# A change to a kernel

A Trainium2 kernel in raw Bass. Each change is traced through the code before it is run; then its result is given, and at the end why.

## The inputs

The reference program's inputs, by name, type and shape:

~~~text
x: float32 [2, 256, 512]
ctx_4096: float32 [2, 512, 512]
L0_attn_Wq: float32 [512, 512]
L0_attn_Wk: float32 [512, 128]
L0_attn_Wv: float32 [512, 128]
L0_attn_Wo: float32 [512, 512]
L0_xattn_Wq: float32 [512, 512]
L0_xattn_bq: float32 [512]
L0_xattn_Wk: float32 [512, 512]
L0_xattn_bk: float32 [512]
L0_ffn_w_gate: float32 [1376, 512]
L0_ffn_w_up: float32 [1376, 512]
L0_ffn_w_down: float32 [512, 1376]
~~~

## The kernel

This version passes the check below. Parts that the changes do not touch are left out, as marked.

~~~python
from contextlib import ExitStack
import numpy as np
import concourse.bass as bass
from concourse import mybir
F32 = mybir.dt.float32
F32R = mybir.dt.float32r
F16 = mybir.dt.float16
BF16 = mybir.dt.bfloat16
ALU = mybir.AluOpType
ACT = mybir.ActivationFunctionType
AX = mybir.AxisListType
P = 128
B, T, D = 2, 256, 512
TT = B * T // P
KD = D // P
HEADS, KV, DH = 32, 8, 16
GROUP = HEADS // KV
NG = B * KV
CTX = 512
PT = CTX // P
INNER = 1376
IT = 11
LAST = INNER - (IT - 1) * P
QK = (HEADS + KV) * DH
QKV = QK + KV * DH
SLOT = 4 * DH
MASKED = -1.0e30
EPS = 1e-5
ROUND = 1.5 * 2.0 ** 23
INTER_SCALE = 1.0 / 16
def inner_rows(it):
    return P if it < IT - 1 else LAST
def decoder_layer(nc, x_d, ctx_d, ctxT_d, wqkv_d, wo_d, xwq_d, xwk_d, bq_d, bk_d,
                  gate_d, up_d, down_d, ident_d, mask_d, rope_d, out_d):
    stack = ExitStack()
    with stack:
        def sb(name, shape, dt=F32, where=stack):
            return where.enter_context(nc.sbuf_tensor(name, shape, dt))
        def sem(name):
            return stack.enter_context(nc.semaphore(name))
# ... lines 41 to 44 left out
        wo = sb("wo", [P, KD, D])
        xwq = sb("xwq", [P, KD, D])
# ... lines 47 to 50 left out
        up_q = sb("up_q", [P, KD, INNER], BF16)
        ident = sb("ident", [P, P])
        identb = sb("identb", [P, P], BF16)
        maskb = sb("maskb", [P, P], BF16)
# ... lines 55 to 58 left out
        ubc = sb("ubc", [P, D])
        bqk = sb("bqk", [P, 2, KD])
        bkbc = sb("bkbc", [P, KD, P])
# ... lines 62 to 76 left out
        part = sb("part", [P, 3, 5])
# ... lines 78 to 114 left out
        ps = stack.enter_context(nc.psum_tensor("ps", [P, 8, D], F32))
# ... lines 116 to 118 left out
        const_in, xw_in, wo_in, raw_in = (
            sem("const_in"), sem("xw_in"), sem("wo_in"), sem("raw_in"))
# ... lines 121 to 123 left out
        consts_set, bkbc_set, stack_set = sem("consts_set"), sem("bkbc_set"), sem("stack_set")
        dot_ready, neground_set = sem("dot_ready"), sem("neground_set")
        var_ready, rstd_ready, xn_ready = sem("var_ready"), sem("rstd_ready"), sem("xn_ready")
        xnT_ps, xnT_sb = sem("xnT_ps"), sem("xnT_sb")
        qkv_ps, rope_read, roped_ready, v_sb = (
            sem("qkv_ps"), sem("rope_read"), sem("roped_ready"), sem("v_sb"))
        hi_ready, lo_ready = sem("hi_ready"), sem("lo_ready")
        stT_ps, stT_act, stT_dve = sem("stT_ps"), sem("stT_act"), sem("stT_dve")
        side_full = [sem(f"side_full{s}") for s in range(4)]
        side_read = [sem(f"side_read{s}") for s in range(4)]
        column_ps, column_read = sem("column_ps"), sem("column_read")
        v_act = sem("v_act")
        u_ps, u_sb = sem("u_ps"), sem("u_sb")
        smax_ps, max_done, mT_ps, m_sb = sem("smax_ps"), sem("max_done"), sem("mT_ps"), sem("m_sb")
        sT_ps, exp_done, causal_done = sem("sT_ps"), sem("exp_done"), sem("causal_done")
        pv_ps, pv_sb, oT_ps, norm_done = sem("pv_ps"), sem("pv_sb"), sem("oT_ps"), sem("norm_done")
        abs_done, inv_ready, pool_whole, dve_whole, tern_ready = (
            sem("abs_done"), sem("inv_ready"), sem("pool_whole"), sem("dve_whole"), sem("tern_ready"))
        tot_ready, dve_step = sem("tot_ready"), sem("dve_step")
# ... lines 143 to 146 left out
        down_ps, out_ready = sem("down_ps"), sem("out_ready")
        def bank(n, width=D):
            return ps[:, n, 0:width]
        TILE_BANK = (0, 5, 6, 7)
        def qkv_bank(t):
            return ps[:, 1 + 2 * (t % 2):3 + 2 * (t % 2), :].rearrange("p a b -> p (a b)")
        NST = 5
        def st_bank(s):
            return 5 + s % 3
        def st_evacuated(eng, s):
            if s >= 2 * NST:
                wait_side_read(eng, "st", s)
                return
            if s % 2 == 0:
                eng.wait_ge(stT_act, s // 2 + 1)
            else:
                eng.wait_ge(stT_dve, s // 2 + 1)
        def st_target(s):
            t, n = divmod(s, NST)
            if n < KV // 2:
                return qsT[t // 2][:, 4 * n:4 * n + 4, (t % 2) * P:(t % 2 + 1) * P]
            return ksT[:, 0:4, t * P:(t + 1) * P]
        def group(i):
            b, g = divmod(i, KV)
            return b, g, g // 2, 64 * (g % 2)
        def chunks(w):
            if w < 2:
                return [(P, k * INNER, INNER) for k in range(KD)]
            quarter = (IT - 1) * D // 4
            return [(P, k * quarter, quarter) for k in range(4)] + [(LAST, (IT - 1) * D, D)]
        def tern_target(w):
            return [gate_q[:, :, :].rearrange("p a b -> p (a b)"),
                    up_q[:, :, :].rearrange("p a b -> p (a b)"), down_q][w]
        CH = [0, 4, 8, 13]
        POOL_CHUNKS = [(0, 0), (0, 1), (1, 1)]
        DVE_CHUNKS = [(w, c) for w in range(3) for c in range(len(chunks(w))) if (w, c) not in POOL_CHUNKS]
        def wait_whole(eng, w, c):
            if (w, c) in POOL_CHUNKS:
                eng.wait_ge(pool_whole, POOL_CHUNKS.index((w, c)) + 1)
            else:
                eng.wait_ge(dve_whole, DVE_CHUNKS.index((w, c)) + 1)
        def norm_no(layer, t):
            return t if layer == 0 else TT + 4 * (t // 2) + 2 * (layer - 1) + t % 2
        BESIDE = [
            ([("pq", 2)], [], [("a", 0, 0), ("part", 0)]),
            ([("rot", 2, 0), ("pk", 2), ("hi", 2, 0)], [], [("pq", 3), ("lo", 2, 0), ("rot", 2, 1), ("hi", 2, 1)]),
            ([("st", 10), ("rot", 3, 0), ("hi", 3, 0)], [],
             [("pk", 3), ("lo", 2, 1), ("lo", 3, 0), ("whole", 0, 0)]),
            ([("rot", 3, 1), ("hi", 3, 1), ("st", 11)], [("st", 12)],
             [("a", 0, 1), ("lo", 3, 1), ("whole", 0, 1), ("tern", 0, 0), ("whole", 0, 2)]),
            ([("st", 13), ("tern", 0, 1)], [("st", 14)], [("a", 1, 0), ("tern", 0, 2), ("whole", 0, 3)]),
            ([("st", 15), ("tern", 0, 3)], [("st", 16)], [("a", 1, 1)]),
            ([("st", 17)], [("st", 18)], [("a", 2, 0)]),
            ([("st", 19), ("abs", 1, 0)], [], [("a", 2, 1), ("abs", 1, 1)]),
            ([("abs", 1, 2)], [], [("a", 3, 0), ("abs", 1, 3)]),
            ([], [], [("a", 3, 1), ("part", 1)]),
            ([], [], [("c",), ("whole", 1, 0), ("whole", 1, 1)]),
            ([("tern", 1, 0)], [], [("cc", 0), ("whole", 1, 2), ("whole", 1, 3), ("tern", 1, 1)]),
            ([("cc", 1), ("tern", 1, 2)], [], [("wo", 0), ("tern", 1, 3)]),
            ([("wo", 1)], [], [("n2", 0)]),
            ([("xT", 1, 0), ("n2", 1)], [], [("xT", 1, 1), ("abs", 2, 0)]),
            ([("g", 0, 0), ("abs", 2, 1)], [], [("g", 0, 1), ("abs", 2, 2), ("abs", 2, 3), ("abs", 2, 4)]),
            ([("xs", 0), ("part", 2)], [], [("xs", 1)]),
# ... lines 210 to 214 left out
        AFTER = [("cc", 3), ("wo", 2),
                 ("ffn", 0), ("wo", 3), ("n2", 2), ("ffn", 1), ("xT", 1, 2), ("n2", 3), ("ffn", 2), ("xT", 1, 3),
                 ("g", 1, 0), ("g", 1, 1), ("ffn", 3), ("xs", 2), ("xs", 3), ("ffn", 4), ("xpT", 2), ("ffn", 5),
                 ("xo", 2), ("xpT", 3), ("ffn", 6), ("n3", 2), ("xo", 3), ("ffn", 7), ("n3", 3), ("xT", 2, 2),
                 ("ffn", 8), ("xT", 2, 3)] + [("ffn", n) for n in range(9, 2 * IT + 1)]
        COLUMN_AT = {2: ("sum", 0), 10: ("sum", 1), 11: ("dot",), 17: ("sum", 2)}
        ST_ON_ACT = (12, 14, 16, 18)
        UP_LOADS, CTX_LOAD, DOWN_LOADS = {3: (0, 1), 4: (2, 3)}, 8, {10: (0, 1), 11: (2, 3)}
        COLUMNS = sorted(COLUMN_AT)
        def column():
            return ps[:, 2, T:T + 1]
        def column_no(piece):
            return [COLUMN_AT[n] for n in COLUMNS].index(piece) + 1
        def beside(it, slot):
            return BESIDE[it][slot]
        in_bank = ("pq", "pk", "st", "a", "c", "cc", "wo", "xT", "g", "xs", "xpT", "xo")
        SIDE_BANKS = (6, 7, 0, 1)
        side_at, used = {}, [0] * len(SIDE_BANKS)
        def take_banks(pieces, turns):
            for n, piece in enumerate([p for p in pieces if p[0] in in_bank]):
                s = turns[n % len(turns)]
                side_at[piece] = (s, used[s])
                used[s] += 1
        take_banks([p for it in range(NG) for slot in range(3) for p in beside(it, slot)] + beside(NG, 0), (0,))
        take_banks(beside(NG, 1) + beside(NG, 2) + [p for it in range(NG + 1, NG + 4) for slot in range(3)
                                                    for p in beside(it, slot)], (2, 3, 0))
        take_banks(AFTER, (1, 0))
        proj_place = up_q[:, :, :].rearrange("p a b -> p (a b)").bitcast(F32)
        def proj(t):
            return proj_place[:, (t % 2) * QK:(t % 2 + 1) * QK]
        def side_bank(*piece):
            return ps[:, SIDE_BANKS[side_at[piece][0]], :]
        def wait_side(eng, *piece):
            s, n = side_at[piece]
            eng.wait_ge(side_full[s], n + 1)
        def wait_side_read(eng, *piece):
            s, n = side_at[piece]
            eng.wait_ge(side_read[s], n + 1)
        def side_done(*piece):
            return side_read[side_at[piece][0]]
        def whole(eng, unit, w, c):
            if ((w, c) in POOL_CHUNKS) != (unit is nc.gpsimd):
                return
            eng.wait_ge(inv_ready, w + 1)
            rows, at, n = chunks(w)[c]
            v = raw[0:rows, at:at + n]
            unit.tensor_scalar(v, v, inv[0:rows, w:w + 1], ROUND, ALU.mult, ALU.add
                               ).then_inc(pool_whole if unit is nc.gpsimd else dve_whole, 1)
# ... lines 263 to 265 left out
            def load_x(t):
                b, q = divmod(t, 2)
                sp.dma_start(x[:, t, :], x_d[b, q * P:(q + 1) * P, :]).then_inc(x_in[t], 16)
# ... lines 269 to 280 left out
            def load_context(b):
                sp.dma_start(ctxT[b][:, :, :], ctxT_d[b].rearrange("(k p) n -> p k n", p=P)
                             ).then_inc(ctxT_in[b], 16)
                sp.dma_start(ctx_n[b][:, :, :], ctx_d[b].rearrange("(k p) n -> p k n", p=P)
                             ).then_inc(ctx_in[b], 16)
            def place_maxima(i):
                b, g, gp, base = group(i)
                sp.wait_ge(m_sb, i + 1)
                sp.wait_ge(smax_ps, i + 1)
                for q in range(2):
                    sp.dma_start(qsT[b][base:base + 1, 4 * gp:4 * gp + 4, q * P:(q + 1) * P].bitcast(F32),
                                 mT[GROUP * q:GROUP * q + GROUP, i % 2, :].bitcast(F32)
                                 ).then_inc(m_placed[i % 2], 16)
# ... lines 294 to 327 left out
            def root(n):
                pool.wait_ge(var_ready, n + 1)
                nc.gpsimd.tensor_tensor(rstd[:, n % 2:n % 2 + 1], veps[:, n % 2:n % 2 + 1],
                                        neghalf[:, :], ALU.pow).then_inc(rstd_ready, 1)
# ... lines 332 to 347 left out
            def side(pieces):
                for piece in pieces:
                    if piece[0] == "whole":
                        whole(pool, nc.gpsimd, *piece[1:])
                    if piece[0] in ("wo", "xo"):
                        root(norm_no(1 if piece[0] == "wo" else 2, piece[1]))
# ... lines 354 to 367 left out
        def _(act):
# ... lines 369 to 372 left out
            def tile_T(t):
                act.wait_ge(xnT_ps, t + 1)
                nc.scalar.copy(xnT[:, :, t * P:(t + 1) * P],
                               bank(TILE_BANK[t]).rearrange("p (k q) -> p k q", k=KD)).then_inc(xnT_sb, 1)
            def heads_high(t, e):
                act.wait_ge(roped_ready, 2 * t + e + 1)
                if t >= 2:
                    act.wait_ge(stT_ps, NST * (t - 1))
                else:
                    act.wait_ge(stack_set, 4)
                r = roped[:, t % 2, :].rearrange("p (h d) -> p h d", d=DH)
                s = stk[:, t % 2, :, :, :].bitcast(F32R)
                if e == 0:
                    nc.scalar.copy(s[:, 0:HEADS, 1:3, :],
                                   r[:, 0:HEADS, :].unsqueeze(2).broadcast_to([P, HEADS, 2, DH])
                                   ).then_inc(hi_ready, 1)
                else:
                    nc.scalar.copy(s[:, HEADS:, 1:4:2, :],
                                   r[:, HEADS:, :].unsqueeze(2).broadcast_to([P, KV, 2, DH])
                                   ).then_inc(hi_ready, 1)
            def stacks(t):
                for s in range(NST * t, NST * t + NST):
                    if s % 2 == 0:
                        act.wait_ge(stT_ps, s + 1)
                        nc.scalar.copy(st_target(s), bank(st_bank(s)).rearrange("p (a q) -> p a q", a=4)
                                       ).then_inc(stT_act, 1)
            def sum_abs(w, c):
                rows, at, n = chunks(w)[c]
                if c == 0:
                    act.wait_ge(raw_in, 16 * [1, 1 + KD, 2 + 2 * KD][w])
                    if w == 1:
                        act.wait_ge(rope_read, 2 * TT)
                nc.scalar.activation(tern_target(w)[0:rows, at:at + n], raw[0:rows, at:at + n], ACT.Abs,
                                     accum_out=part[0:rows, w, c:c + 1]).then_inc(abs_done, 1)
            def ternary(w, c):
                rows, at, n = chunks(w)[c]
                wait_whole(act, w, c)
                act.wait_ge(abs_done, CH[w + 1])
                act.wait_ge(neground_set, 1)
                nc.scalar.activation(tern_target(w)[0:rows, at:at + n], raw[0:rows, at:at + n], ACT.Sign,
                                     bias=neground[0:rows, :]).then_inc(tern_ready, 1)
            def xattn_prob(t):
                act.wait_ge(xnb_ready, t + 1)
                if t >= 2:
                    wait_side(act, "xpT", t - 2)
                nc.scalar.activation(xprob[:, t % 2, :], side_bank("xs", t), ACT.Exp, bias=xnb[:, t:t + 1],
                                     scale=D ** -0.5, accum_out=xsum[:, t:t + 1]).then_inc(side_done("xs", t), 1)
            def ffn_gate(n):
                it = n % IT
                r = inner_rows(it)
                act.wait_ge(gate_ps, n + 1)
                if n >= 2:
                    act.wait_ge(inter_ready, n - 1)
                nc.scalar.mul(gate_s[0:r, n % 2, :], ps[0:r, 0 + n % 2, 0:T], INTER_SCALE).then_inc(gate_sb, 1)
            def ffn_high(n):
                r = inner_rows(n % IT)
                act.wait_ge(inter_ready, n + 1)
                if n >= 3:
                    act.wait_ge(down_ps, n - 2)
                nc.scalar.copy(in_hi[0:r, n % 3, :], inter[0:r, n % 2, :]).then_inc(in_hi_ready, 1)
            def side(pieces):
                for piece in pieces:
# ... lines 435 to 437 left out
                    if kind == "a":
                        m, half = arg
                        nc.scalar.copy(amat[:, m, half * T:(half + 1) * T], side_bank(*piece)[:, 0:T]
                                       ).then_inc(side_done(*piece), 1)
                    elif kind == "pq":
                        wait_side(act, *piece)
                        nc.scalar.copy(proj(arg[0])[:, 0:D], side_bank(*piece)).then_inc(side_done(*piece), 1)
                    elif kind == "pk":
                        wait_side(act, *piece)
                        nc.scalar.copy(vaug[:, arg[0], :, 0:DH], side_bank(*piece)[:, KV * DH:2 * KV * DH].rearrange(
                            "p (h d) -> p h d", h=KV)).then_inc(v_act, 1)
                        nc.scalar.copy(proj(arg[0])[:, D:QK], side_bank(*piece)[:, 0:KV * DH]
                                       ).then_inc(side_done(*piece), 1)
                    elif kind == "hi":
                        heads_high(*arg)
                    elif kind == "st" and arg[0] in ST_ON_ACT:
                        wait_side(act, *piece)
                        nc.scalar.copy(st_target(arg[0]), side_bank(*piece).rearrange("p (a q) -> p a q", a=4)
                                       ).then_inc(side_done(*piece), 1)
                    elif kind == "abs":
                        sum_abs(*arg)
                    elif kind == "tern":
                        ternary(*arg)
                    elif kind == "cc":
                        nc.scalar.copy(ctx_cols[:, :, arg[0] * P:(arg[0] + 1) * P],
                                       side_bank(*piece).rearrange("p (k q) -> p k q", k=KD)
                                       ).then_inc(side_done(*piece), 1)
                    elif kind == "xT":
                        layer, t = arg
                        wait_side(act, *piece)
                        src = side_bank(*piece).rearrange("p (k q) -> p k q", k=KD)
                        if layer == 1:
                            nc.scalar.copy(xnT[:, :, t * P:(t + 1) * P], src).then_inc(side_done(*piece), 1)
                        else:
                            nc.scalar.copy(h_hi[:, :, t * P:(t + 1) * P], src).then_inc(hT_hi, 1)
                    elif kind == "g":
                        b, half = arg
                        for j in range(2):
                            m = 2 * half + j
                            ins = nc.scalar.activation(gT[:, m, b * T:(b + 1) * T],
                                                       side_bank(*piece)[:, j * T:(j + 1) * T],
                                                       ACT.Identity, bias=cvec[:, m:m + 1])
                        ins.then_inc(side_done(*piece), 1)
                    elif kind == "xs":
                        xattn_prob(arg[0])
                    elif kind == "xpT":
                        t = arg[0]
                        if t >= 2:
                            wait_side(act, "xo", t - 2)
                        nc.scalar.copy(xprobT[:, t % 2, :, :], side_bank(*piece).rearrange("p (k q) -> p k q", k=PT)
                                       ).then_inc(side_done(*piece), 1)
                    elif kind == "ffn":
                        if arg[0] < B * IT:
                            ffn_gate(arg[0])
                            ffn_high(arg[0])
            act.wait_ge(consts_set, 3)
            nc.scalar.mul(neground[:, :], neghalf[:, :], 2.0 * ROUND).then_inc(neground_set, 1)
            tile_T(0)
            tile_T(1)
            heads_high(0, 0)
            tile_T(2)
            heads_high(0, 1)
            tile_T(3)
            sum_abs(0, 0)
            heads_high(1, 0)
            heads_high(1, 1)
            sum_abs(0, 1)
            stacks(0)
            stacks(1)
            act.wait_ge(u_ps, 1)
            nc.scalar.copy(ubc[:, :], bank(0)).then_inc(u_sb, 1)
            sum_abs(0, 2)
            sum_abs(0, 3)
            for it in range(NG + 4):
                i = it - 2
                if 0 <= i < NG:
                    act.wait_ge(sT_ps, i + 1)
                    if i >= 2:
                        act.wait_ge(pv_ps, i - 1)
# ... lines 517 to 520 left out
                if 0 <= i < NG:
                    act.wait_ge(pv_ps, i + 1)
                    if i >= 2:
                        act.wait_ge(oT_ps, i - 1)
                    nc.scalar.copy(oT[:, i % 2, :], bank(7, T)).then_inc(pv_sb, 1)
                side(beside(it, 2))
            side(AFTER)
        @block.vector
        def _(dve):
            steps = [0]
            def link(ins):
                steps[0] += 1
                ins.then_inc(dve_step, 1)
                dve.wait_ge(dve_step, steps[0])
            def tile_of(n):
                return n if n < TT else 2 * ((n - TT) // 4) + n % 2
            def stats(n):
                s = n % 2
                link(nc.vector.bn_stats(stat[:, s, :], x[:, tile_of(n), :]))
                link(nc.vector.bn_aggr(mv[:, s, :], stat[:, s, :]))
                if n >= 2:
                    dve.wait_ge(rstd_ready, n - 1)
                nc.vector.tensor_scalar(veps[:, s:s + 1], mv[:, s, 1:2], EPS, None, ALU.add).then_inc(var_ready, 1)
            def normalise(n, transposed):
                s = n % 2
                dve.wait_ge(rstd_ready, n + 1)
                transposed()
                nc.vector.tensor_scalar(xn[:, s, :], x[:, tile_of(n), :], mv[:, s, 0:1], rstd[:, s:s + 1],
                                        ALU.subtract, ALU.mult).then_inc(xn_ready, 1)
            def rotate(t, e):
                lo, hi = (0, HEADS) if e == 0 else (HEADS, HEADS + KV)
                nh = hi - lo
                if t < 2:
                    dve.wait_ge(qkv_ps, 2 * t + e + 1)
                    src = qkv_bank(t)[:, lo * DH:]
                else:
                    name = ("pq" if e == 0 else "pk", t)
                    wait_side_read(dve, *name)
                    src = proj(t)[:, lo * DH:hi * DH]
                    dve.wait_ge(hi_ready, 2 * (t - 2) + e + 1)
                to = roped[:, t % 2, lo * DH:hi * DH]
                tmp = rope_tmp[:, lo * DH:hi * DH]
                halves = src[:, 0:nh * DH].rearrange("p (h e d) -> p h e d", e=2, d=DH // 2)
                cos = rope[:, t % 2, 0, :].unsqueeze(1).broadcast_to([P, nh, DH])
                nc.vector.tensor_tensor(to.rearrange("p (h d) -> p h d", d=DH),
                                        src[:, 0:nh * DH].rearrange("p (h d) -> p h d", d=DH), cos, ALU.mult)
                if e == 1 and t < 2:
                    nc.vector.tensor_copy(vaug[:, t, :, 0:DH], src[:, nh * DH:nh * DH + KV * DH].rearrange(
                        "p (h d) -> p h d", h=KV)).then_inc(v_sb, 1)
                for half in range(2):
                    sin = rope[:, t % 2, 1, half * 8:half * 8 + 8].unsqueeze(1).broadcast_to([P, nh, DH // 2])
                    ins = nc.vector.tensor_tensor(tmp.rearrange("p (h e d) -> p h e d", e=2, d=DH // 2)[:, :, half, :],
                                                  halves[:, :, 1 - half, :], sin, ALU.mult)
                ins.then_inc(rope_read, 1)
                dve.wait_ge(rope_read, 2 * t + e + 1)
                nc.vector.tensor_tensor(to, to, tmp, ALU.add).then_inc(roped_ready, 1)
            def heads_low(t, e):
                dve.wait_ge(hi_ready, 2 * t + e + 1)
                r = roped[:, t % 2, :].rearrange("p (h d) -> p h d", d=DH)
                s = stk[:, t % 2, :, :, :]
                w = s.bitcast(F32R)
                if e == 0:
                    nc.vector.tensor_tensor(w[:, 0:HEADS, 3, :], r[:, 0:HEADS, :], s[:, 0:HEADS, 1, :],
                                            ALU.subtract).then_inc(lo_ready, 1)
                else:
                    nc.vector.tensor_tensor(w[:, HEADS:, 2, :], r[:, HEADS:, :], s[:, HEADS:, 1, :],
                                            ALU.subtract).then_inc(lo_ready, 1)
            def stacks(t):
                for s in range(NST * t, NST * t + NST):
                    if s % 2 == 1:
                        dve.wait_ge(stT_ps, s + 1)
                        nc.vector.tensor_copy(st_target(s), bank(st_bank(s)).rearrange("p (a q) -> p a q", a=4)
                                              ).then_inc(stT_dve, 1)
            link(nc.vector.memset(part[:, :, :], 0.0))
            for t in range(TT):
                dve.wait_ge(x_in[t], 16)
                stats(t)
                normalise(t, lambda: t >= 2 and dve.wait_ge(xnT_ps, t - 1))
            dve.wait_ge(const_in, 16 * 4)
            for t in range(2):
                rotate(t, 0)
                rotate(t, 1)
                heads_low(t, 0)
                heads_low(t, 1)
                if t == 1:
                    stacks(0)
            nc.vector.tensor_tensor_reduce(stat[:, 0, 0:KD], bqk[:, 0, :], bqk[:, 1, :], 1.0, 0.0,
                                           ALU.mult, ALU.add, dotp[:, :]).then_inc(dot_ready, 1)
            stacks(1)
            def scale_of(w):
                nc.vector.tensor_scalar(scl[:, w:w + 1], column(), 1.0 / (D * INNER), None,
                                        ALU.mult).then_inc(column_read, 1)
                dve.wait_ge(column_read, column_no(("sum", w)))
                link(nc.vector.tensor_scalar(tot[:, w:w + 1], scl[:, w:w + 1], EPS, None, ALU.add))
                nc.vector.reciprocal(inv[:, w:w + 1], tot[:, w:w + 1]).then_inc(inv_ready, 1)
            def sum_parts(w):
                dve.wait_ge(abs_done, CH[w + 1])
                nc.vector.tensor_reduce(tot[:, w:w + 1], part[:, w, :], AX.X, ALU.add).then_inc(tot_ready, 1)
            def add_self(t):
                wait_side(dve, "wo", t)
                nc.vector.tensor_tensor(x[:, t, :], x[:, t, :], side_bank("wo", t), ALU.add
                                        ).then_inc(side_done("wo", t), 1)
                wait_side_read(dve, "wo", t)
                stats(norm_no(1, t))
            def before(layer, t):
                n = norm_no(layer, t) - 2
                if n >= TT:
                    wait_side(dve, "xT", 1 + (n - TT) % 4 // 2, tile_of(n))
                else:
                    dve.wait_ge(xnT_ps, n + 1)
            def cross_input(t):
                normalise(norm_no(1, t), lambda: before(1, t))
                dve.wait_ge(u_sb, 1)
                dve.wait_ge(column_read, column_no(("dot",)))
                dve.wait_ge(xn_ready, norm_no(1, t) + 1)
                link(nc.vector.tensor_tensor_reduce(rope_tmp[:, 0:D], xn[:, norm_no(1, t) % 2, :], ubc[:, :], 1.0,
                                                    0.0, ALU.mult, ALU.add, xr[:, t:t + 1]))
                link(nc.vector.tensor_tensor(xr[:, t:t + 1], xr[:, t:t + 1], cvec[:, KD:KD + 1], ALU.add))
            def x_bias(t):
                c = slice(t, t + 1)
                wait_side(dve, "xs", t)
                link(nc.vector.tensor_reduce(xmx[:, c], side_bank("xs", t), AX.X, ALU.max))
                link(nc.vector.tensor_tensor(xmx[:, c], xmx[:, c], xr[:, c], ALU.add))
                link(nc.vector.tensor_tensor(xnb[:, c], xr[:, c], xmx[:, c], ALU.subtract))
                nc.vector.tensor_scalar(xnb[:, c], xnb[:, c], D ** -0.5, None, ALU.mult).then_inc(xnb_ready, 1)
            def add_cross(t):
                wait_side_read(dve, "xs", t)
                link(nc.vector.reciprocal(xrs[:, t:t + 1], xsum[:, t:t + 1]))
                wait_side(dve, "xo", t)
                nc.vector.scalar_tensor_tensor(out=x[:, t, :], in0=side_bank("xo", t), scalar=xrs[:, t:t + 1],
                                               in1=x[:, t, :], op0=ALU.mult, op1=ALU.add
                                               ).then_inc(side_done("xo", t), 1)
                wait_side_read(dve, "xo", t)
                stats(norm_no(2, t))
            def h_low(t):
                dve.wait_ge(hT_hi, t + 1)
                nc.vector.tensor_tensor(h_lo[:, :, t * P:(t + 1) * P],
                                        side_bank("xT", 2, t).rearrange("p (k q) -> p k q", k=KD),
                                        h_hi[:, :, t * P:(t + 1) * P], ALU.subtract
                                        ).then_inc(side_done("xT", 2, t), 1)
# ... lines 661 to 681 left out
            def take_column(piece):
                dve.wait_ge(column_ps, column_no(piece))
                if piece[0] == "dot":
                    nc.vector.tensor_copy(cvec[:, KD:KD + 1], column()).then_inc(column_read, 1)
                    return
                scale_of(piece[1])
                if piece[1] == 2:
                    link(nc.vector.tensor_tensor(out_scale[:, 0:1], scl[:, 0:1], scl[:, 1:2], ALU.mult))
                    link(nc.vector.tensor_scalar(out_scale[:, 1:2], out_scale[:, 0:1], scl[:, 2:3],
                                                 1.0 / INTER_SCALE, ALU.mult, ALU.mult))
# ... lines 692 to 764 left out
        def _(pe):
            def transpose_tile(to, src):
                for k in range(KD):
                    mm = nc.tensor.transpose(to[:, k * P:(k + 1) * P], src[:, k * P:(k + 1) * P], ident[:, :])
                return mm
            def tile_T(t):
                pe.wait_ge(xn_ready, t + 1)
                transpose_tile(bank(TILE_BANK[t]), xn[:, t % 2, :]).then_inc(xnT_ps, 1)
            def project(out, t, e):
                lo, hi = ((0, D), (D, QKV))[e]
                for k in range(KD):
                    if t == 0:
                        pe.wait_ge(wqkv_in[k], 16)
                    mm = nc.tensor.matmul(out, xnT[:, k, t * P:(t + 1) * P], wqkv[:, k, lo:hi],
                                          start=(k == 0), stop=(k == KD - 1))
                return mm
            def stack_T(to, s):
                t = s // NST
                for a in range(4):
                    h = 8 * (s - NST * t) + 2 * a
                    mm = nc.tensor.transpose(to[:, a * P:(a + 1) * P],
                                             stk[:, t % 2, h:h + 2, :, :].rearrange("p h c d -> p (h c d)"),
                                             ident[:, :])
                return mm
            def stacks(t):
                for s in range(NST * t, NST * t + NST):
                    pe.wait_ge(lo_ready, 2 * t + 1 + (s % NST) // (NST - 1))
                    if s >= 3:
                        st_evacuated(pe, s - 3)
                    stack_T(bank(st_bank(s)), s).then_inc(stT_ps, 1)
            def side_products(pieces):
                for piece in pieces:
                    kind, arg = piece[0], piece[1:]
                    if piece in side_at:
                        s, n = side_at[piece]
                        to = side_bank(*piece)
                        if n >= 1:
                            pe.wait_ge(side_read[s], n)
                    if kind == "pq":
                        pe.wait_ge(xnT_sb, arg[0] + 1)
                        mm = project(to, arg[0], 0)
                    elif kind == "pk":
                        mm = project(to[:, 0:QKV - D], arg[0], 1)
                    elif kind == "st":
                        n = arg[0]
                        pe.wait_ge(lo_ready, 2 * (n // NST) + 1 + (n % NST) // (NST - 1))
                        mm = stack_T(to, n)
                    elif kind == "a":
                        m, half = arg
                        if m == 0:
                            pe.wait_ge(xw_in, 32)
                        for k in range(KD):
                            mm = nc.tensor.matmul(to[:, 0:T], xwq[:, k, m * P:(m + 1) * P],
                                                  xwk[:, k, half * T:(half + 1) * T],
                                                  start=(k == 0), stop=(k == KD - 1))
                    elif kind == "c":
                        for k in range(KD):
                            mm = nc.tensor.matmul(to, bqbc[:, k, :], xwk[:, k, :],
                                                  start=(k == 0), stop=(k == KD - 1))
                    elif kind == "cc":
                        t = arg[0]
                        pe.wait_ge(norm_done, 2 * KV * (t // 2 + 1))
                        mm = transpose_tile(to, ctx_tok[t // 2][:, t % 2, :])
                    elif kind == "wo":
                        t = arg[0]
                        wait_side_read(pe, "cc", t)
                        pe.wait_ge(wo_in, 16)
                        for k in range(KD):
# ... lines 833 to 920 left out
            for t in range(2):
                pe.wait_ge(xnT_sb, t + 1)
                project(qkv_bank(t)[:, 0:D], t, 0).then_inc(qkv_ps, 1)
                tile_T(t + 1)
                project(qkv_bank(t)[:, D:QKV], t, 1).then_inc(qkv_ps, 1)
            tile_T(3)
            pe.wait_ge(bkbc_set, 4)
            pe.wait_ge(xw_in, 32)
            pe.wait_ge(xnT_sb, TT)
            for k in range(KD):
                mm = nc.tensor.matmul(bank(0), bkbc[:, k, :], xwq[:, k, :], start=(k == 0), stop=(k == KD - 1))
            mm.then_inc(u_ps, 1)
            stacks(0)
            stacks(1)
            def scores_by_query(i):
                b, g, gp, base = group(i)
                rows = slice(base, base + 64)
                if i == 0:
                    pe.wait_ge(u_sb, 1)
                    pe.wait_ge(rope_read, 4)
                    pe.wait_ge(v_sb, 2)
                if i == KV:
                    pe.wait_ge(v_act, 2)
                    for s in range(2 * NST, 4 * NST):
                        st_evacuated(pe, s)
                if i >= 1:
                    pe.wait_ge(max_done, 2 * i)
                keys = ksT[rows, gp, b * T:(b + 1) * T]
                tri = maskb[:, :].unsqueeze(1)
                nc.tensor.matmul(bank(0).rearrange("p (h k) -> p h k", h=4), identb[:, :],
                                 tri.broadcast_to([P, 4, P]), start=True, stop=False, skip_group_check=True)
                for n in (1, 2):
                    if n == 2 and i >= 1:
                        pe.wait_ge(m_sb, i)
                        if i in COLUMN_AT:
                            pe.wait_ge(column_read, column_no(COLUMN_AT[i]))
                    nc.tensor.matmul(bank(n).rearrange("p (h k) -> p h k", h=2)[:, :, P:2 * P], identb[:, :],
                                     tri.broadcast_to([P, 2, P]), start=True, stop=False, skip_group_check=True)
                for h in range(GROUP):
                    at = 0
                    nc.tensor.matmul(ps[:, 0, h * P:(h + 1) * P], qsT[b][rows, 4 * gp + h, at:at + P],
                                     keys[:, 0:P], start=False, stop=True, skip_group_check=True)
                for h in range(GROUP):
                    at = P
                    mm = nc.tensor.matmul(ps[:, 1 + h // 2, (h % 2) * T:(h % 2 + 1) * T],
                                          qsT[b][rows, 4 * gp + h, at:at + P], keys,
                                          start=False, stop=True, skip_group_check=True)
                mm.then_inc(smax_ps, 1)
            def maxima_T(i):
                pe.wait_ge(max_done, 2 * (i + 1))
                nc.tensor.transpose(ps[0:2 * GROUP, 2, 0:P], mx[:, i % 2, :, :].rearrange("p q h -> p (q h)"),
                                    ident[:, :]).then_inc(mT_ps, 1)
            def column_sum(piece):
                if piece[0] == "dot":
                    pe.wait_ge(dot_ready, 1)
                    terms = dotp[:, :]
                else:
                    pe.wait_ge(tot_ready, piece[1] + 1)
                    terms = tot[:, piece[1]:piece[1] + 1]
                nc.tensor.matmul(column(), ones[:, :], terms, start=True, stop=True).then_inc(column_ps, 1)
# ... lines 981 to 1008 left out
            def output_T(i):
                pe.wait_ge(pv_sb, i + 1)
                for q in range(2):
                    mm = nc.tensor.transpose(ps[:, 7, T + q * P:T + (q + 1) * P], oT[:, i % 2, q * P:(q + 1) * P],
                                             ident[:, :])
                mm.then_inc(oT_ps, 1)
            pe.wait_ge(consts_set, 3)
            for s in range(2 * NST - 3, 2 * NST):
                st_evacuated(pe, s)
            for it in range(NG + 4):
                if 0 <= it - 4 < NG:
                    output_T(it - 4)
                if it in COLUMN_AT:
# ... lines 1022 to 1036 left out
def kernel(**inputs):
# ... lines 1038 to 1059 left out
    args = [nc.dram_tensor(k, v.shape, F32, kind="ExternalInput").ap() for k, v in arrays.items()]
    out = nc.dram_tensor("out_dram", (B, T, D), F32, kind="ExternalOutput").ap()
# ... lines 1062 to 1065 left out
~~~

## The check

Each version is built for the chip and then run in the instruction-level simulator with its race detector on. The run must end, and the outputs must be finite and agree with the reference within bounds. A version can fail by a data race, a semaphore race, a deadlock, NaN or inf, wrong values, a read of memory that it has not written, or a refusal by the build. The simulator fills memory that was never written with NaN and refuses most reads of bytes that still belong to an earlier tile.

## Change 1, to the kernel above

~~~diff
--- before.py
+++ after.py
@@ -133,7 +133,6 @@
         side_read = [sem(f"side_read{s}") for s in range(4)]
         column_ps, column_read = sem("column_ps"), sem("column_read")
         v_act = sem("v_act")
-        u_ps, u_sb = sem("u_ps"), sem("u_sb")
         smax_ps, max_done, mT_ps, m_sb = sem("smax_ps"), sem("max_done"), sem("mT_ps"), sem("m_sb")
         sT_ps, exp_done, causal_done = sem("sT_ps"), sem("exp_done"), sem("causal_done")
         pv_ps, pv_sb, oT_ps, norm_done = sem("pv_ps"), sem("pv_sb"), sem("oT_ps"), sem("norm_done")
@@ -188,19 +187,18 @@
         def norm_no(layer, t):
             return t if layer == 0 else TT + 4 * (t // 2) + 2 * (layer - 1) + t % 2
         BESIDE = [
-            ([("pq", 2)], [], [("a", 0, 0), ("part", 0)]),
-            ([("rot", 2, 0), ("pk", 2), ("hi", 2, 0)], [], [("pq", 3), ("lo", 2, 0), ("rot", 2, 1), ("hi", 2, 1)]),
-            ([("st", 10), ("rot", 3, 0), ("hi", 3, 0)], [],
-             [("pk", 3), ("lo", 2, 1), ("lo", 3, 0), ("whole", 0, 0)]),
-            ([("rot", 3, 1), ("hi", 3, 1), ("st", 11)], [("st", 12)],
-             [("a", 0, 1), ("lo", 3, 1), ("whole", 0, 1), ("tern", 0, 0), ("whole", 0, 2)]),
-            ([("st", 13), ("tern", 0, 1)], [("st", 14)], [("a", 1, 0), ("tern", 0, 2), ("whole", 0, 3)]),
-            ([("st", 15), ("tern", 0, 3)], [("st", 16)], [("a", 1, 1)]),
-            ([("st", 17)], [("st", 18)], [("a", 2, 0)]),
-            ([("st", 19), ("abs", 1, 0)], [], [("a", 2, 1), ("abs", 1, 1)]),
-            ([("abs", 1, 2)], [], [("a", 3, 0), ("abs", 1, 3)]),
-            ([], [], [("a", 3, 1), ("part", 1)]),
-            ([], [], [("c",), ("whole", 1, 0), ("whole", 1, 1)]),
+            ([], [], [("pq", 3), ("part", 0)]),
+            ([("rot", 3, 0), ("hi", 3, 0)], [("st", 10)], [("pk", 3)]),
+            ([("rot", 3, 1), ("hi", 3, 1)], [("st", 11), ("lo", 3, 0)], [("u",), ("whole", 0, 0)]),
+            ([("lo", 3, 1), ("st", 12)], [("st", 13)],
+             [("a", 0, 0), ("whole", 0, 1), ("tern", 0, 0), ("whole", 0, 2)]),
+            ([("st", 14)], [("st", 15)], [("a", 0, 1), ("tern", 0, 1), ("whole", 0, 3)]),
+            ([("st", 16), ("tern", 0, 2)], [("st", 17)], [("a", 1, 0), ("tern", 0, 3)]),
+            ([("st", 18)], [("st", 19)], [("a", 1, 1)]),
+            ([("abs", 1, 0)], [], [("a", 2, 0), ("abs", 1, 1)]),
+            ([("abs", 1, 2)], [], [("a", 2, 1), ("abs", 1, 3)]),
+            ([("c",)], [], [("a", 3, 0), ("part", 1)]),
+            ([], [], [("a", 3, 1), ("whole", 1, 0), ("whole", 1, 1)]),
             ([("tern", 1, 0)], [], [("cc", 0), ("whole", 1, 2), ("whole", 1, 3), ("tern", 1, 1)]),
             ([("cc", 1), ("tern", 1, 2)], [], [("wo", 0), ("tern", 1, 3)]),
             ([("wo", 1)], [], [("n2", 0)]),
@@ -218,8 +216,9 @@
                  ("xo", 2), ("xpT", 3), ("ffn", 6), ("n3", 2), ("xo", 3), ("ffn", 7), ("n3", 3), ("xT", 2, 2),
                  ("ffn", 8), ("xT", 2, 3)] + [("ffn", n) for n in range(9, 2 * IT + 1)]
         COLUMN_AT = {2: ("sum", 0), 10: ("sum", 1), 11: ("dot",), 17: ("sum", 2)}
-        ST_ON_ACT = (12, 14, 16, 18)
-        UP_LOADS, CTX_LOAD, DOWN_LOADS = {3: (0, 1), 4: (2, 3)}, 8, {10: (0, 1), 11: (2, 3)}
+        EARLY = 3
+        ST_ON_ACT = (10, 11, 13, 15, 17, 19)
+        UP_LOADS, CTX_LOAD, DOWN_LOADS = {4: (0,), 5: (1, 2, 3)}, 8, {10: (0, 1), 11: (2, 3)}
         COLUMNS = sorted(COLUMN_AT)
         def column():
             return ps[:, 2, T:T + 1]
@@ -227,7 +226,7 @@
             return [COLUMN_AT[n] for n in COLUMNS].index(piece) + 1
         def beside(it, slot):
             return BESIDE[it][slot]
-        in_bank = ("pq", "pk", "st", "a", "c", "cc", "wo", "xT", "g", "xs", "xpT", "xo")
+        in_bank = ("pq", "pk", "u", "st", "a", "c", "cc", "wo", "xT", "g", "xs", "xpT", "xo")
         SIDE_BANKS = (6, 7, 0, 1)
         side_at, used = {}, [0] * len(SIDE_BANKS)
         def take_banks(pieces, turns):
@@ -239,9 +238,7 @@
         take_banks(beside(NG, 1) + beside(NG, 2) + [p for it in range(NG + 1, NG + 4) for slot in range(3)
                                                     for p in beside(it, slot)], (2, 3, 0))
         take_banks(AFTER, (1, 0))
-        proj_place = up_q[:, :, :].rearrange("p a b -> p (a b)").bitcast(F32)
-        def proj(t):
-            return proj_place[:, (t % 2) * QK:(t % 2 + 1) * QK]
+        proj_place = up_q[:, :, :].rearrange("p a b -> p (a b)").bitcast(F32)[:, 0:QK]
         def side_bank(*piece):
             return ps[:, SIDE_BANKS[side_at[piece][0]], :]
         def wait_side(eng, *piece):
@@ -441,13 +438,16 @@
                                        ).then_inc(side_done(*piece), 1)
                     elif kind == "pq":
                         wait_side(act, *piece)
-                        nc.scalar.copy(proj(arg[0])[:, 0:D], side_bank(*piece)).then_inc(side_done(*piece), 1)
+                        nc.scalar.copy(proj_place[:, 0:D], side_bank(*piece)).then_inc(side_done(*piece), 1)
                     elif kind == "pk":
                         wait_side(act, *piece)
                         nc.scalar.copy(vaug[:, arg[0], :, 0:DH], side_bank(*piece)[:, KV * DH:2 * KV * DH].rearrange(
                             "p (h d) -> p h d", h=KV)).then_inc(v_act, 1)
-                        nc.scalar.copy(proj(arg[0])[:, D:QK], side_bank(*piece)[:, 0:KV * DH]
+                        nc.scalar.copy(proj_place[:, D:QK], side_bank(*piece)[:, 0:KV * DH]
                                        ).then_inc(side_done(*piece), 1)
+                    elif kind == "u":
+                        wait_side(act, *piece)
+                        nc.scalar.copy(ubc[:, :], side_bank(*piece)).then_inc(side_done(*piece), 1)
                     elif kind == "hi":
                         heads_high(*arg)
                     elif kind == "st" and arg[0] in ST_ON_ACT:
@@ -495,19 +495,18 @@
             tile_T(0)
             tile_T(1)
             heads_high(0, 0)
+            heads_high(0, 1)
             tile_T(2)
-            heads_high(0, 1)
             tile_T(3)
-            sum_abs(0, 0)
             heads_high(1, 0)
             heads_high(1, 1)
-            sum_abs(0, 1)
+            sum_abs(0, 0)
             stacks(0)
+            heads_high(2, 0)
+            heads_high(2, 1)
             stacks(1)
-            act.wait_ge(u_ps, 1)
-            nc.scalar.copy(ubc[:, :], bank(0)).then_inc(u_sb, 1)
-            sum_abs(0, 2)
-            sum_abs(0, 3)
+            for c in range(1, 4):
+                sum_abs(0, c)
             for it in range(NG + 4):
                 i = it - 2
                 if 0 <= i < NG:
@@ -550,13 +549,14 @@
             def rotate(t, e):
                 lo, hi = (0, HEADS) if e == 0 else (HEADS, HEADS + KV)
                 nh = hi - lo
-                if t < 2:
+                if t < EARLY:
                     dve.wait_ge(qkv_ps, 2 * t + e + 1)
                     src = qkv_bank(t)[:, lo * DH:]
                 else:
                     name = ("pq" if e == 0 else "pk", t)
                     wait_side_read(dve, *name)
-                    src = proj(t)[:, lo * DH:hi * DH]
+                    src = proj_place[:, lo * DH:hi * DH]
+                if t >= 2:
                     dve.wait_ge(hi_ready, 2 * (t - 2) + e + 1)
                 to = roped[:, t % 2, lo * DH:hi * DH]
                 tmp = rope_tmp[:, lo * DH:hi * DH]
@@ -564,7 +564,7 @@
                 cos = rope[:, t % 2, 0, :].unsqueeze(1).broadcast_to([P, nh, DH])
                 nc.vector.tensor_tensor(to.rearrange("p (h d) -> p h d", d=DH),
                                         src[:, 0:nh * DH].rearrange("p (h d) -> p h d", d=DH), cos, ALU.mult)
-                if e == 1 and t < 2:
+                if e == 1 and t < EARLY:
                     nc.vector.tensor_copy(vaug[:, t, :, 0:DH], src[:, nh * DH:nh * DH + KV * DH].rearrange(
                         "p (h d) -> p h d", h=KV)).then_inc(v_sb, 1)
                 for half in range(2):
@@ -602,11 +602,14 @@
                 rotate(t, 1)
                 heads_low(t, 0)
                 heads_low(t, 1)
-                if t == 1:
-                    stacks(0)
+            stacks(0)
             nc.vector.tensor_tensor_reduce(stat[:, 0, 0:KD], bqk[:, 0, :], bqk[:, 1, :], 1.0, 0.0,
                                            ALU.mult, ALU.add, dotp[:, :]).then_inc(dot_ready, 1)
+            rotate(2, 0)
+            rotate(2, 1)
             stacks(1)
+            heads_low(2, 0)
+            heads_low(2, 1)
             def scale_of(w):
                 nc.vector.tensor_scalar(scl[:, w:w + 1], column(), 1.0 / (D * INNER), None,
                                         ALU.mult).then_inc(column_read, 1)
@@ -630,7 +633,7 @@
                     dve.wait_ge(xnT_ps, n + 1)
             def cross_input(t):
                 normalise(norm_no(1, t), lambda: before(1, t))
-                dve.wait_ge(u_sb, 1)
+                wait_side_read(dve, "u")
                 dve.wait_ge(column_read, column_no(("dot",)))
                 dve.wait_ge(xn_ready, norm_no(1, t) + 1)
                 link(nc.vector.tensor_tensor_reduce(rope_tmp[:, 0:D], xn[:, norm_no(1, t) % 2, :], ubc[:, :], 1.0,
@@ -787,6 +790,8 @@
                                              ident[:, :])
                 return mm
             def stacks(t):
+                if t == 0:
+                    pe.wait_ge(xnT_sb, TT)
                 for s in range(NST * t, NST * t + NST):
                     pe.wait_ge(lo_ready, 2 * t + 1 + (s % NST) // (NST - 1))
                     if s >= 3:
@@ -800,6 +805,8 @@
                         to = side_bank(*piece)
                         if n >= 1:
                             pe.wait_ge(side_read[s], n)
+                    if kind in ("u", "a", "c"):
+                        pe.wait_ge(xw_in, 32)
                     if kind == "pq":
                         pe.wait_ge(xnT_sb, arg[0] + 1)
                         mm = project(to, arg[0], 0)
@@ -811,11 +818,14 @@
                         mm = stack_T(to, n)
                     elif kind == "a":
                         m, half = arg
-                        if m == 0:
-                            pe.wait_ge(xw_in, 32)
                         for k in range(KD):
                             mm = nc.tensor.matmul(to[:, 0:T], xwq[:, k, m * P:(m + 1) * P],
                                                   xwk[:, k, half * T:(half + 1) * T],
+                                                  start=(k == 0), stop=(k == KD - 1))
+                    elif kind == "u":
+                        pe.wait_ge(bkbc_set, 4)
+                        for k in range(KD):
+                            mm = nc.tensor.matmul(to, bkbc[:, k, :], xwq[:, k, :],
                                                   start=(k == 0), stop=(k == KD - 1))
                     elif kind == "c":
                         for k in range(KD):
@@ -924,23 +934,20 @@
                 tile_T(t + 1)
                 project(qkv_bank(t)[:, D:QKV], t, 1).then_inc(qkv_ps, 1)
             tile_T(3)
-            pe.wait_ge(bkbc_set, 4)
-            pe.wait_ge(xw_in, 32)
-            pe.wait_ge(xnT_sb, TT)
-            for k in range(KD):
-                mm = nc.tensor.matmul(bank(0), bkbc[:, k, :], xwq[:, k, :], start=(k == 0), stop=(k == KD - 1))
-            mm.then_inc(u_ps, 1)
             stacks(0)
+            pe.wait_ge(rope_read, 2)
+            pe.wait_ge(v_sb, 1)
+            for e, (lo, hi) in enumerate(((0, D), (D, QKV))):
+                project(qkv_bank(2)[:, lo:hi], 2, e).then_inc(qkv_ps, 1)
             stacks(1)
             def scores_by_query(i):
                 b, g, gp, base = group(i)
                 rows = slice(base, base + 64)
                 if i == 0:
-                    pe.wait_ge(u_sb, 1)
-                    pe.wait_ge(rope_read, 4)
-                    pe.wait_ge(v_sb, 2)
+                    pe.wait_ge(rope_read, 2 * EARLY)
+                    pe.wait_ge(v_sb, EARLY)
                 if i == KV:
-                    pe.wait_ge(v_act, 2)
+                    pe.wait_ge(v_act, TT - EARLY)
                     for s in range(2 * NST, 4 * NST):
                         st_evacuated(pe, s)
                 if i >= 1:
~~~

### Trace

1. The hunks in order.
- `u_ps`, `u_sb` are removed.
- `BESIDE` iterations 0 to 10 are rewritten: pq2, pk2, rot2, hi2 and lo2 go, "u" appears, and "c" moves to iteration 9, slot 0.
- `EARLY = 3` is added; `ST_ON_ACT` is now 10, 11, 13, 15, 17, 19; `UP_LOADS` is `{4: (0,), 5: (1, 2, 3)}`.
- "u" joins `in_bank`. `proj_place` becomes one buffer of QK floats inside `up_q`.
- ACT: "pq"/"pk" use the new buffer, a "u" branch copies to `ubc`, and the prologue is reordered with heads_high(2,*).
- DVE: tiles below 3 are read from PSUM; rotate(2,*) and heads_low(2,*) join the prologue; cross_input waits on "u".
- PE: stacks(0) waits for `xnT_sb` 4; "u" becomes a side product; tile 2 is projected into banks 1 and 2; waits at i == 0 and i == KV change.

2. Start of the prologue. ACT now runs heads_high(0,1) before tile_T(2). It needs `roped_ready` 2, so rotate(0,1), so `qkv_ps` 2. Can PE give that without tile_T(2) on ACT? PE waits `xnT_sb` 1, projects (0,0), transposes tile 1 (`xn_ready` 2) and projects (0,1). DVE normalises tiles 2 and 3 after `xnT_ps` 1 and 2, both given by then. The t=1 trip needs `xnT_sb` 2, which tile_T(1) gave first. There is no cycle.

3. Banks 5, 6, 7 in stacks(0). They held tiles 1, 2, 3 (`TILE_BANK = (0, 5, 6, 7)`). The removed block held `pe.wait_ge(xnT_sb, TT)`; the new line in stacks(0) restores it. Bank 0 was last read by tile_T(0), so the same wait covers the first score matmul. The removed u product leaves no other reader of bank 0.

4. Tile 2 in banks 1 and 2. `qkv_bank(2)` is `ps[:, 1:3, :]`; columns 0:512 are bank 1 and 512:768 are bank 2, so each matmul keeps to one bank. The old readers are rotate(0,0), rotate(0,1) and the `vaug` copy of tile 0. PE waits `rope_read` 2 and `v_sb` 1. The second increment sits on the last read of rotate(0,1), and the Trainium skill describes the VectorE queue as strict FIFO. `xnT` tile 2 is covered by `xnT_sb` 4, and `wqkv` was awaited at t == 0. During rotate(2,0) DVE reads bank 1 while PE may fill bank 2; these are different banks. This closes on those waits.

5. The interlock of stacks(0). PE s=3 waits `stT_act` 1 and s=4 waits `stT_dve` 1. ACT reaches stacks(0) after heads_high(1,1), which needs `roped_ready` 4 from `qkv_ps` 4, already issued. DVE reaches stacks(0) after heads_low(1,1), which needs `hi_ready` 4. ACT's sum_abs(0,0) needs only `raw_in` 16. All five transposes finish.

6. Tile 2 through the stack. DVE rotate(2,0) waits `qkv_ps` 5 and `hi_ready` 1; rotate(2,1) waits 6 and 2. The slot `roped[:, 0]` was read by heads_high(0,*), covered by `hi_ready`, and by heads_low(0,*), covered by the `rope_read` waits in rotate(1,0) and rotate(1,1). ACT heads_high(2,*) waits `roped_ready` 5 and 6, and `stT_ps` 5, so PE has finished reading `stk[:, 0]`. DVE runs stacks(1) before heads_low(2,*), whose `hi_ready` 5 and 6 also carry the `stT_ps` order.

7. Does stacks(1) deadlock? PE s=5..9 wait `stT_act` 2, `stT_dve` 2, `stT_act` 3, `stT_dve` 3, `stT_act` 4. The last is ACT's s=6, behind heads_high(2,1), which needs rotate(2,1), which DVE runs before stacks(1), which needs `qkv_ps` 6, issued before stacks(1) on PE. The chain ends. PE then waits for s=7, 8, 9 before the loop.

8. Main loop, bank 6. The order is pq3 (0), st10 (1), pk3 (2), st11 (3), u (4), st12 (5), st13 (6), a00 (7), and so on. PE waits `side_read[0]` n before each piece, so ACT and DVE increments are serialised. rotate(3,0) waits 1 and rotate(3,1) waits 3, which are exactly the pq3 and pk3 copies. The two write separate column ranges of `proj_place`. One buffer suffices, since only tile 3 uses it.

9. Tile 3 order. rot(3,0) needs `hi_ready` 3, and hi(3,0) needs `roped_ready` 7 and `stT_ps` 10. lo(3,0) waits `hi_ready` 7, and lo(3,1) waits 8, after hi(3,1) at iteration 2. `lo_ready` runs 1 to 8 in order. st10..13 need 5, st14 needs 6, st15..18 (from iteration 4) need 7, st19 at iteration 6 needs 8. All arrive earlier.

10. Who empties each stack? ACT takes 10, 11, 13, 15, 17, 19, all in slot 1; 12, 14, 16, 18 are in slot 0 for DVE. Is slot 1 walked by ACT and PE at iterations 1 and 2, and by DVE for lo(3,0)? Before, slot 1 held only ACT stacks from iteration 3 on. The `side` calls for slots 0 and 1 on ACT, and the DVE and PE loops, are left out. No printed line shows a gap; this stays an unproved point.

11. `v_sb` and `v_act`. DVE copies `vaug` tiles 0, 1, 2, so `v_sb` reaches 3 = EARLY. ACT copies only tile 3, so `v_act` reaches 1 = TT - EARLY. `rope_read` 6 is reached before the loop. At i == 8 the waits for st10..19 find all pieces issued by iteration 6. `sum_abs(1,0)` waits `rope_read` 8, protecting `up_q` while it serves as `proj_place`.

12. "u". PE waits `bkbc_set` 4 and `xw_in` 32. ACT waits side_full, copies to `ubc` and increments side_read. cross_input waits `side_read[0]` 5, which is u's own index 4 plus 1. "a" loses its m == 0 test for a broader wait. "c" at iteration 9 follows u's `bkbc_set` wait on PE and has its own `xw_in` wait; its DVE branch is left out.

13. Ternary work. whole(0,0) at iteration 2 and (0,1) at 3 give `pool_whole` 1, 2; (0,2) at 3 and (0,3) at 4 give `dve_whole` 1, 2. tern(0,0..3) fall at iterations 3, 4, 5, 5 in index order. Could the up loads block SP? The old table had iteration 4 loading chunk 3, whose ternary came at iteration 5 slot 0. The new one loads chunk 3 at iteration 5, with its ternary at iteration 5 slot 2, a shorter lag. The load waits themselves are left out. abs(1,0) at iteration 7 needs `raw_in` 80, with four up loads queued by iteration 5.

14. Space and operands. No buffer grows. `proj_place` needs 640 of 2752 floats. VectorE reading PSUM tile 2 beside `rope` in SBUF has only one PSUM input, which is legal.

15. Weighing. The riskiest access is the tile 2 projection over banks 1 and 2, closed by `pe.wait_ge(rope_read, 2)` and `pe.wait_ge(v_sb, 1)`, with `rope_read` 6 and `v_sb` 3 closing the later reuse. The remaining doubt is the unseen handling of slot 1 in early iterations, which would show as a hang. The printed lines point to a pass.

Verdict before the run: it passes the check (chance of passing: 77 in 100).

### Result

The version failed with a data race.

~~~text
RaceCondition: Single-core race (core 0)
READ(maskb) without proper synchronization with prior op WRITE(maskb) which is Pool instruction #18, but this READ is only synchronized with Pool instructions through #16.
Prior Instruction I-192 :  PL TensorCopy out=[dt.bfloat16@maskb_set:[[128, 128], [1, 128]]] in=[dt.float32@maskf_set:[[128, 128], [1, 128]]]  update:S[bkbc_set]++1
Current Instruction I-1524 :  PE Matmult wait:S[v_sb]>=3 out=[dt.float32@ps_set:[[4096, 128], [1, 512]]] in=[dt.bfloat16@maskb_set:[[128, 128], [0, 4], [1, 128]], dt.bfloat16@identb_set:[[128, 128], [1, 128]]] start_tensor_calc=True stop_tensor_calc=False tile_size=(128, 128) tile_position=(0, 0) 
~~~

## Trying a fix

The message pairs Pool instruction #18, I-192, which writes `maskb` and adds one to `bkbc_set`, with the PE matmul I-1524, which reads `maskb` as its moving operand and is ordered only through Pool #16. That matmul waits `v_sb` 3 and spans 512 columns with a fourfold broadcast, so it is the mask product into `bank(0)` in `scores_by_query(0)`. The old PE prologue ran `pe.wait_ge(bkbc_set, 4)` before the u product. Program order on PE carried that wait to the mask products. The change moves it into the "u" branch, at iteration 2, slot 2, after the first scores. `consts_set` 3 does not reach Pool #18. The repair has to restore the wait ahead of the first mask product. The block for `i == 0` fits, since it guards the reader itself. The `xw_in` wait that moved in the same way is repeated at "u", "a" and "c" and needs no mending.

~~~diff
--- before.py
+++ after.py
@@ -945,4 +945,5 @@
                 rows = slice(base, base + 64)
                 if i == 0:
+                    pe.wait_ge(bkbc_set, 4)
                     pe.wait_ge(rope_read, 2 * EARLY)
                     pe.wait_ge(v_sb, EARLY)
~~~

`bkbc_set` 4 is the count that the passing kernel awaited before its mask products, and every later read of `maskb` on PE follows this wait in queue order. Its increments come from setup, so a new deadlock is unlikely. The wait in the "u" branch becomes redundant but harmless. The remaining risk is a second fault hidden by the early stop, above all in the left-out handling of slot 1 on DVE or in the load waits. A pass is more likely than not. Chance of passing: 80 in 100.

The patched version passed the check.

The run confirms that the restored wait cures the race and that the untraced slot 1 handling does not hang; the patched version was not run on a chip. The change keeps its new order. The wait under "u" is now redundant on PE. Another place to mend is beside `pe.wait_ge(consts_set, 3)` before the loop. That the increments of `bkbc_set` "come from setup" is a guess beyond the one in the message.

## Why change 1 failed

The rule comes from the Trainium skill's architecture overview: the engines run independently, and unsynchronised access to the same memory is a real hazard. A wait ahead of an engine's later work also protects that work's accesses to buffers that its semaphore's name does not mention, if the increments it counts sit on the writes of those buffers or, where these are compute writes, on later compute instructions of the same engine. Before the change, the prologue's wait for the u product did this for the mask.

The missing order exists on a chip too: PE could read an unfinished mask and give wrong maxima. Whether the timing on a chip would expose it was not tested.

The trace in hindsight. Step 3 went wrong. It took up the removed block but followed only `pe.wait_ge(xnT_sb, TT)`, the one wait restored in `stacks(0)`. Step 1 had also left the block's `bkbc_set` and `xw_in` waits off its list. Step 12 then recorded both waits for "u", without asking what ran on PE between the old place and the new one.

It was assumed that `bkbc_set` protects only what "u" and "c" read. The printed code shows `scores_by_query` reading `maskb` and `identb` with no wait named for them, and only earlier general waits standing before it. That should have raised the question of who orders `maskb`, even with the Pool writes not printed.

Step 15 ranked the tile 2 projection as the riskiest access, and named slot 1 as the remaining doubt; neither is the fault, and the patched version passed with both unchanged. Steps 4 and 7 hold.

To carry over. When a block is deleted and its semaphore wait moves to a later point on the same engine, list every read and write between the old and new places. For each buffer there that another engine or a DMA also accesses, name what still orders the two, and do so not only for the buffer the semaphore is named after.
